# A change to a kernel

A Trainium2 kernel in Tile for eight cores. Each change is traced through the code before it is run; then its result is given, and at the end why.

## The inputs

From the reference program:

~~~python
kernel_name = 'mk_decoder_preln_d1_seqx_r4_874529'
~~~

The reference program's inputs, by name, type and shape, before any split over the cores:

~~~text
x: bfloat16 [2, 1024, 256]
ctx_1024: bfloat16 [2, 77, 256]
L0_attn_g1: bfloat16 [256]
L0_attn_Wq: bfloat16 [1024, 256]
L0_attn_Wkv: bfloat16 [128, 256]
L0_attn_Wout: bfloat16 [256, 1024]
L0_attn_g2: bfloat16 [256]
L0_xattn_W_q: bfloat16 [256, 256]
L0_xattn_b_q: bfloat16 [256]
L0_xattn_W_k: bfloat16 [256, 256]
L0_xattn_b_k: bfloat16 [256]
L0_xattn_W_v: bfloat16 [256, 256]
L0_xattn_b_v: bfloat16 [256]
L0_xattn_W_out: bfloat16 [256, 256]
L0_xattn_b_out: bfloat16 [256]
L0_ffn_w_router: bfloat16 [256, 4]
L0_ffn_w_v: bfloat16 [4, 256, 2048]
L0_ffn_w_proj: bfloat16 [4, 1024, 256]
~~~

## The kernel

This version passes the check below.

~~~python
import math
import concourse.bass as bass
import concourse.tile as tile
from concourse import masks, mybir
A = mybir.AluOpType
AF = mybir.ActivationFunctionType
BF = mybir.dt.bfloat16
F32 = mybir.dt.float32
X = mybir.AxisListType.X
EPS = 1e-5
def bc(ap, axis, n):
    sh = list(ap.shape)
    sh[axis] = n
    return ap.broadcast_to(sh)
def flat(ap):
    return ap.rearrange("p a b -> p (a b)")
def input_shard_spec():
    return {"x": ("core_a", None, None), "ctx_1024": ("core_a", None, None)}
def kernel(tc, ins, outs):
    nc = tc.nc
    out = outs[0]
    pid = nc.partition_id()
    j = nc.snap(pid % 4)
    x, ctx = ins["x"], ins["ctx_1024"]
    V, S, G, T = nc.vector, nc.scalar, nc.gpsimd, nc.tensor
    with tc.sbuf_pool(name="c", bufs=1) as c, tc.sbuf_pool(name="w", bufs=2) as w, \
            tc.psum_pool(name="ps", bufs=1) as ps:
        def bank(tag, dt=F32):
            n = 1024 if tag in "SV" else 512
            return ps.tile([128, n if dt == F32 else 2 * n], dt, name=tag, tag=tag, bufs=2 if tag == "S" else 1)
        S.preload_act_table_set("natural_log_exp_and_others")
        xo = c.tile([128, 2, 256], BF, name="xo")
        xk = c.tile([128, 8, 256], BF, name="xk")
        wq = c.tile([128, 8, 256], BF, name="wq")
        wkv = c.tile([128, 256], BF, name="wkv")
        g1 = c.tile([128, 2], BF, name="g1")
        xs = x[0].rearrange("(i j) d -> j i d", j=4)
        xsj = xs[bass.ds(j, 1)].rearrange("j (t p) d -> p (j t) d", p=128)
        xkv = x[0].rearrange("(k p) d -> p k d", p=128)
        sy = nc.sync
        nc.scalar.dma_start(out=wkv[:], in_=ins["L0_attn_Wkv"][:, :])
        nc.scalar.dma_start(out=wq[:], in_=ins["L0_attn_Wq"][:].rearrange("(m p) d -> p m d", p=128))
        sy.dma_start(out=xk[:, 0:4, :], in_=xkv[:, 0:4, :])
        sy.dma_start(out=xo[:], in_=xsj)
        sy.dma_start(out=g1[:], in_=ins["L0_attn_g1"][:].rearrange("(t p) -> p t", p=128))
        sy.dma_start(out=xk[:, 4:8, :], in_=xkv[:, 4:8, :])
        cx = c.tile([77, 256], BF, name="cx")
        sy.dma_start(out=cx[:], in_=ctx[0])
        wx = {}
        for n in ("k", "q", "v", "out"):
            wx[n] = c.tile([128, 2, 256], BF, name="wx" + n)
            sy.dma_start(out=wx[n][:], in_=ins["L0_xattn_W_" + n][:].rearrange("(t p) d -> p t d", p=128))
        wout = c.tile([128, 2, 1024], BF, name="wout")
        sy.dma_start(out=wout[:], in_=ins["L0_attn_Wout"][:].rearrange("(t p) d -> p t d", p=128))
        bq = c.tile([128, 2], BF, name="bq")
        sy.dma_start(out=bq[:], in_=ins["L0_xattn_b_q"][:].rearrange("(t p) -> p t", p=128))
        bk = c.tile([128, 2], BF, name="bk")
        sy.dma_start(out=bk[:], in_=ins["L0_xattn_b_k"][:].rearrange("(t p) -> p t", p=128))
        bvb = c.tile([77, 256], BF, name="bvb")
        sy.dma_start(out=bvb[:], in_=bc(ins["L0_xattn_b_v"][:].unsqueeze(0), 0, 77))
        g2b = c.tile([128, 256], BF, name="g2b")
        sy.dma_start(out=g2b[:], in_=bc(ins["L0_attn_g2"][:].unsqueeze(0), 0, 128))
        bob = c.tile([128, 256], BF, name="bob")
        sy.dma_start(out=bob[:], in_=bc(ins["L0_xattn_b_out"][:].unsqueeze(0), 0, 128))
        wr = c.tile([128, 2, 4], BF, name="wr")
        sy.dma_start(out=wr[:], in_=ins["L0_ffn_w_router"][:].rearrange("(t p) e -> p t e", p=128))
        wv, wp = [], []
        for e in range(4):
            t_ = c.tile([128, 2, 2048], BF, name=f"wv{e}")
            sy.dma_start(out=t_[:], in_=ins["L0_ffn_w_v"][e].rearrange("(t p) h -> p t h", p=128))
            wv.append(t_)
            t_ = c.tile([128, 8, 256], BF, name=f"wp{e}")
            sy.dma_start(out=t_[:], in_=ins["L0_ffn_w_proj"][e].rearrange("(t p) h -> p t h", p=128))
            wp.append(t_)
        zz = c.tile([128, 512], BF, name="zz")
        V.memset(zz[:], 0.0)
        pz = bank("Y")
        for _ in range(9):
            T.matmul(pz[:], lhsT=zz[:, 0:128], rhs=zz[:], start=True, stop=True)
        ident = c.tile([128, 128], BF, name="ident")
        masks.make_identity(nc, ident[:])
        epsb = c.tile([128, 1], F32, name="epsb")
        G.memset(epsb[:], EPS)
        eps2 = c.tile([128, 1], F32, name="eps2")
        G.memset(eps2[:], EPS * EPS)
        mhalf = c.tile([128, 1], F32, name="mhalf")
        G.memset(mhalf[:], -0.5)
        ln4 = c.tile([128, 1], F32, name="ln4")
        G.memset(ln4[:], math.log(4.0))
        tiny = c.tile([128, 1], F32, name="tiny")
        G.memset(tiny[:], 1e-37)
        B2 = c.tile([128, 128], BF, name="B2")
        G.memset(B2[:], 0.0)
        G.memset(B2[0:64, 0:64], 1.0)
        G.memset(B2[64:128, 64:128], 1.0)
        vaug = c.tile([128, 8, 65], BF, name="vaug")
        G.memset(vaug[:, :, 64:65], 1.0)
        jt = c.tile([128, 32], F32, name="jt")
        G.iota(jt[:], pattern=[[4, 32]], base=0, channel_multiplier=-1, allow_small_or_imprecise_dtypes=True)
        bm = c.tile([128, 8], BF, name="bm")
        G.memset(bm[:], 1.0)
        G.affine_select(out=bm[:], in_=bm[:], pattern=[[-16, 8]], compare_op=A.is_ge, fill=0.0, base=0, channel_multiplier=1)
        G.affine_select(out=bm[:], in_=bm[:], pattern=[[16, 8]], compare_op=A.is_ge, fill=0.0, base=15, channel_multiplier=-1)
        iota4 = c.tile([128, 4], F32, name="iota4")
        G.iota(iota4[:], pattern=[[1, 4]], base=0, channel_multiplier=0, allow_small_or_imprecise_dtypes=True)
        mask = c.tile([128, 32], BF, name="mask")
        thr = c.tile([128, 4, 32], F32, name="thr")
        for jj in range(4):
            V.tensor_scalar(thr[:, jj, :], jt[:], float(jj), 0.0, A.add, A.is_ge)
        V.tensor_copy(mask[:], flat(thr[:, bass.ds(j, 1), :]))
        ptiles = {}
        for d in range(4):
            ptiles[d] = [c.tile([128, 8, 128], BF, name=f"P{d}_{b}") for b in range(4 if d == 0 else 2)]
            for t_ in ptiles[d]:
                if d:
                    G.memset(t_[:, :, 0:32 * d], 0.0)
        lg = []
        for t in range(2):
            t_ = c.tile([128, 8], F32, name=f"lg{t}")
            G.memset(t_[:], -3.0e38)
            lg.append(t_)
        def stats(src_, mv):
            st = w.tile([128, 6], F32, name="st", bufs=4)
            V.bn_stats(st[:], src_)
            V.bn_aggr(mv, st[:])
        def rstd(dst, var):
            ve = w.tile([128, 1], F32, name="ve")
            V.tensor_scalar(ve[:], var, EPS, None, A.add)
            G.tensor_tensor(dst, ve[:], mhalf[:], A.pow)
        def cp(eng, d, s_):
            if eng is S:
                S.copy(d, s_)
            else:
                eng.tensor_copy(d, s_)
        mv = c.tile([128, 10, 2], F32, name="mv")
        rx = c.tile([128, 10], F32, name="rx")
        g1f = c.tile([128, 2], F32, name="g1f")
        xnT = c.tile([128, 2, 1024], BF, name="xnT")
        xoT = c.tile([128, 2, 256], BF, name="xoT")
        wkT = c.tile([128, 2, 2, 64], BF, name="wkT")
        wkvT = c.tile([128, 2, 128], BF, name="wkvT")
        wqT = c.tile([128, 2, 1024], BF, name="wqT")
        khT = c.tile([128, 1024], BF, name="khT")
        rk = c.tile([128, 8], F32, name="rk")
        qh = c.tile([128, 8, 256], BF, name="qh")
        woutT = c.tile([128, 8, 256], BF, name="woutT")
        def src(i):
            return xo[:, i, :] if i < 2 else xk[:, i - 2, :]
        def ln_group(grp, tag, eng):
            lo, hi = grp[0], grp[-1] + 1
            for i in grp:
                stats(src(i), mv[:, i, :])
            S.activation(rx[:, lo:hi], mv[:, lo:hi, 1], AF.Ln, bias=eps2[:], scale=1.0 + EPS)
            S.activation(rx[:, lo:hi], rx[:, lo:hi], AF.Exp, scale=-0.5)
            pt = bank(tag, BF)
            n_ = len(grp) * 128
            for k_, i in enumerate(grp):
                xn = w.tile([128, 256], BF, name="xn", bufs=4)
                V.tensor_scalar(xn[:], src(i), mv[:, i, 0:1], rx[:, i:i + 1], A.subtract, A.mult)
                for t in range(2):
                    o = t * n_ + k_ * 128
                    T.transpose(pt[:, o:o + 128], xn[:, t * 128:(t + 1) * 128], ident[:])
            d = xoT[:, :, lo * 128:hi * 128] if lo < 2 else xnT[:, :, (lo - 2) * 128:(hi - 2) * 128]
            cp(eng, d, pt[:, 0:2 * n_].rearrange("p (t q) -> p t q", t=2))
        def kv_group(grp, tk, tv):
            ksl = slice(grp * 512, (grp + 1) * 512)
            if tk == tv:
                b_ = bank(tk)
                pkT, pk = b_[:, 0:512], b_[:, 512:1024]
            else:
                pkT, pk = bank(tk)[:], bank(tv)[:]
            for n_ in range(4):
                kb = grp * 4 + n_
                for t in range(2):
                    T.matmul(pk[:, n_ * 128:(n_ + 1) * 128], lhsT=xnT[:, t, kb * 128:(kb + 1) * 128], rhs=wkvT[:, t, :],
                             start=(n_ == 0 and t == 0), stop=True, skip_group_check=True)
            for t in range(2):
                T.matmul(pkT, lhsT=wkT[:, t].rearrange("p a b -> p (a b)"), rhs=xnT[:, t, ksl], start=(t == 0), stop=(t == 1))
            pkv = pk.rearrange("p (n two d) -> p n two d", n=4, two=2)
            sq = w.tile([128, 4, 64], F32, name="sq")
            S.activation(sq[:], pkv[:, :, 0, :], AF.Square)
            S.copy(khT[:, ksl], pkT)
            rg = rk[:, grp * 4:grp * 4 + 4]
            V.tensor_reduce(rg, sq[:], X, A.add)
            V.tensor_scalar(rg, rg, 1e-24, None, A.max)
            S.activation(rg, rg, AF.Ln)
            S.activation(rg, rg, AF.Exp, scale=-0.5, bias=ln4[:])
            V.tensor_copy(vaug[:, grp * 4:grp * 4 + 4, 0:64], pkv[:, :, 1, :])
        def q_half(t, mh, tq, ssb):
            tok = slice(t * 128, (t + 1) * 128)
            pq = bank(tq)
            for m_ in range(4):
                m = mh * 4 + m_
                for tt in range(2):
                    T.matmul(pq[:, m_ * 128:(m_ + 1) * 128], lhsT=wqT[:, tt, m * 128:(m + 1) * 128],
                             rhs=xoT[:, tt, tok], start=(tt == 0 and m_ == 0), stop=True, skip_group_check=True)
            sq2 = w.tile([128, 512], BF, name="sq2")
            S.activation(sq2[:], pq[:, 0:512], AF.Square)
            T.matmul(ssb, lhsT=B2[:], rhs=sq2[:], start=True, stop=True)
            rq = w.tile([128, 512], F32, name="rq")
            S.activation(rq[:], ssb, AF.Ln, bias=tiny[:])
            S.activation(rq[:], rq[:], AF.Exp, scale=-0.5, bias=ln4[:])
            V.scalar_tensor_tensor(qh[:, mh * 4:mh * 4 + 4, tok], rq[:].rearrange("p (m q) -> p m q", m=4), 6.4e13,
                                   pq[:, 0:512].rearrange("p (m q) -> p m q", m=4), A.min, A.mult)
        V.tensor_copy(g1f[:], g1[:])
        ln_group((0,), "C", S)
        pw = bank("Y", BF)
        for t in range(2):
            T.transpose(pw[:, t * 128:(t + 1) * 128], wkv[:, t * 128:(t + 1) * 128], ident[:])
        for t in range(2):
            V.tensor_scalar(wkvT[:, t, :], pw[:, t * 128:(t + 1) * 128], g1f[:, t:t + 1], None, A.mult)
        for dup in range(2):
            G.tensor_copy(wkT[:, :, dup, :], wkvT[:, :, 0:64])
        ln_group((2, 3, 4, 5), "S", S)
        pw = bank("V", BF)
        for t in range(2):
            for m in range(8):
                T.transpose(pw[:, (t * 8 + m) * 128:(t * 8 + m + 1) * 128], wq[:, m, t * 128:(t + 1) * 128], ident[:])
            S.activation(wqT[:, t, :], pw[:, t * 1024:(t + 1) * 1024], AF.Copy, scale=g1f[:, t:t + 1])
        kv_group(0, "S", "S")
        ssb = bank("V")
        for mh in range(2):
            q_half(0, mh, "S", ssb[:, mh * 512:(mh + 1) * 512])
        cnt = {0: 0, 1: 0, 2: 0, 3: 0}
        def attention(t):
            on = c.tile([128, 16, 64], BF, name=f"on{t}")
            for mh in range(2):
                pv = bank("V")
                kbs = list(range(4 * t, 4 * t + 4)) + list(range(4 * t))
                for kb in kbs:
                    d = max(kb - 4 * t, 0)
                    lo = 32 * d
                    n_ = 128 - lo
                    sp = bank("S")
                    for par in range(2):
                        T.matmul(sp[:, par * 512:par * 512 + 4 * n_].rearrange("p (m q) -> p m q", m=4),
                                 lhsT=khT[par * 64:par * 64 + 64, kb * 128:(kb + 1) * 128],
                                 rhs=qh[par * 64:par * 64 + 64, mh * 4:mh * 4 + 4, t * 128 + lo:t * 128 + 128],
                                 start=True, stop=True)
                    P = ptiles[d][cnt[d] % len(ptiles[d])]
                    cnt[d] += 1
                    sv = sp[:].rearrange("p (a f) -> p a f", a=2)[:, :, 0:4 * n_]
                    S.activation(P[:, :, lo:128], sv if d == 0 else sv.rearrange("p a (m q) -> p a m q", m=4), AF.Exp,
                                 scale=rk[:, kb:kb + 1])
                    if kb >= 4 * t:
                        G.tensor_tensor(P[:, :, lo:lo + 32], P[:, :, lo:lo + 32], bc(mask[:].unsqueeze(1), 1, 8), A.mult)
                    for s_ in range(8):
                        o = (s_ // 4) * 512 + (s_ % 4) * 65
                        T.matmul(pv[:, o:o + 65], lhsT=P[:, s_, :], rhs=vaug[:, kb, :],
                                 start=(kb == kbs[0] and s_ % 4 == 0), stop=(kb == kbs[-1]), skip_group_check=True)
                pvv = pv[:].rearrange("p (a f) -> p a f", a=2)[:, :, 0:260].rearrange("p a (m d) -> p a m d", m=4)
                rl = w.tile([128, 2, 4], F32, name="rl")
                V.reciprocal(rl[:], pvv[:, :, :, 64])
                onv = on[:].rearrange("p (m a) d -> p a m d", a=2)
                for par in range(2):
                    V.tensor_tensor(onv[:, par, mh * 4:mh * 4 + 4, :], pvv[:, par, :, 0:64],
                                    bc(rl[:, par].unsqueeze(2), 2, 64), A.mult)
            return on
        ctxT = c.tile([128, 2, 77], BF, name="ctxT")
        kz = c.tile([128, 2, 8, 77], BF, name="kz")
        v2a = c.tile([77, 16, 17], BF, name="v2a")
        wT = {n: c.tile([128, 2, 256], BF, name="wT" + n) for n in ("k", "v", "q", "out")}
        def xprep():
            for a_ in ("k", "v"), ("q", "out"):
                pt = bank("Y", BF)
                for i_, n in enumerate(a_):
                    for t in range(2):
                        for o in range(2):
                            f = ((i_ * 2 + t) * 2 + o) * 128
                            T.transpose(pt[:, f:f + 128], wx[n][:, o, t * 128:(t + 1) * 128], ident[:])
                    V.tensor_copy(flat(wT[n][:]), pt[:, i_ * 512:(i_ + 1) * 512])
                if a_[0] == "k":
                    pt = bank("Y", BF)
                    for t in range(2):
                        T.transpose(pt[:, t * 128:t * 128 + 77], cx[:, t * 128:(t + 1) * 128], ident[:77, :77])
                    V.tensor_copy(ctxT[:], pt[:, 0:256].rearrange("p (t k) -> p t k", k=128)[:, :, 0:77])
                    pk = bank("Y")
                    for o in range(2):
                        for t in range(2):
                            T.matmul(pk[:, o * 77:(o + 1) * 77], lhsT=wT["k"][:, t, o * 128:(o + 1) * 128], rhs=ctxT[:, t, :],
                                     start=(o == 0 and t == 0), stop=True, skip_group_check=True)
                    for t in range(2):
                        T.matmul(pk[0:77, 256:512], lhsT=ctxT[:, t, :], rhs=wT["v"][:, t, :], start=False, stop=(t == 1),
                                 skip_group_check=True)
                    k2 = c.tile([128, 2, 77], BF, name="k2")
                    for o in range(2):
                        V.tensor_scalar(k2[:, o, :], pk[:, o * 77:(o + 1) * 77], bk[:, o:o + 1], None, A.add)
                    G.memset(v2a[:, :, 16:17], 1.0)
                    V.tensor_tensor(v2a[:, :, 0:16], pk[0:77, 256:512].rearrange("p (h d) -> p h d", d=16),
                                    bvb[:].rearrange("p (h d) -> p h d", d=16), A.add)
                    for o in range(2):
                        G.tensor_tensor(kz[:, o], bc(k2[:, o, :].unsqueeze(1), 1, 8), bc(bm[:].unsqueeze(2), 2, 77), A.mult)
            for h_ in range(2):
                pt = bank("Y", BF)
                for k_ in range(4):
                    for t in range(2):
                        f = (k_ * 2 + t) * 128
                        T.transpose(pt[:, f:f + 128], wout[:, t, (h_ * 4 + k_) * 128:(h_ * 4 + k_ + 1) * 128], ident[:])
                V.tensor_copy(flat(woutT[:, h_ * 4:h_ * 4 + 4, :]), pt[:])
        def ln_T(xsrc, dst):
            mvv = w.tile([128, 2], F32, name="mvv")
            stats(xsrc, mvv[:])
            r = w.tile([128, 1], F32, name="rr")
            rstd(r[:], mvv[:, 1:2])
            xn = w.tile([128, 256], BF, name="xn2")
            V.tensor_scalar(xn[:], xsrc, mvv[:, 0:1], r[:], A.subtract, A.mult)
            pt = bank("C", BF)
            for t in range(2):
                T.transpose(pt[:, t * 128:(t + 1) * 128], xn[:, t * 128:(t + 1) * 128], ident[:])
            V.tensor_copy(dst, pt[:, 0:256].rearrange("p (t q) -> p t q", t=2))
        x2 = c.tile([128, 2, 256], F32, name="x2")
        xnT3 = c.tile([128, 2, 2, 128], BF, name="xnT3")
        ohs = [c.tile([128, 4], F32, name=f"oh{t}") for t in range(2)]
        def chain(t, on):
            oT = w.tile([128, 8, 128], BF, name="oT")
            po = None
            for mh in range(2):
                pt = bank("CV"[mh], BF)
                for k_ in range(4):
                    kt = mh * 4 + k_
                    T.transpose(pt[:, k_ * 128:(k_ + 1) * 128], flat(on[:, 2 * kt:2 * kt + 2, :]), ident[:])
                V.tensor_copy(flat(oT[:, mh * 4:mh * 4 + 4, :]), pt[:, 0:512])
                if mh == 0:
                    po = bank("C")
                for k_ in range(4):
                    kt = mh * 4 + k_
                    T.matmul(po[:, 0:256], lhsT=oT[:, kt, :], rhs=woutT[:, kt, :], start=(kt == 0), stop=(kt == 7))
            mvv = w.tile([128, 2], F32, name="mvv")
            stats(po[:, 0:256], mvv[:])
            t1 = w.tile([128, 256], F32, name="t1")
            V.scalar_tensor_tensor(t1[:], po[:, 0:256], mvv[:, 0:1], g2b[:], A.subtract, A.mult)
            r = w.tile([128, 1], F32, name="rr")
            rstd(r[:], mvv[:, 1:2])
            x1 = w.tile([128, 256], F32, name="x1")
            V.scalar_tensor_tensor(x1[:], t1[:], r[:], xo[:, t, :], A.mult, A.add)
            x1b = w.tile([128, 256], F32, name="x1b")
            G.tensor_tensor(x1b[:], x1[:], bob[:], A.add)
            xnT2 = w.tile([128, 2, 128], BF, name="xnT2")
            ln_T(x1[:], xnT2[:])
            pq = bank("C")
            for o in range(2):
                for tt in range(2):
                    T.matmul(pq[:, o * 128:(o + 1) * 128], lhsT=wT["q"][:, tt, o * 128:(o + 1) * 128], rhs=xnT2[:, tt, :],
                             start=(o == 0 and tt == 0), stop=True, skip_group_check=True)
            q2T = w.tile([128, 2, 128], BF, name="q2T")
            for o in range(2):
                V.tensor_scalar(q2T[:, o, :], pq[:, o * 128:(o + 1) * 128], bq[:, o:o + 1], None, A.add)
            P2 = w.tile([77, 16, 128], BF, name="P2")
            g = 4 if t == 0 else 8
            for i_ in range(16 // g):
                sp = bank("YC"[i_ % 2] if t == 0 else "V")
                for h_ in range(g):
                    h = i_ * g + h_
                    T.matmul(sp[0:77, h_ * 128:(h_ + 1) * 128], lhsT=kz[:, h // 8, h % 8, :], rhs=q2T[:, h // 8, :],
                             start=(h_ % 4 == 0), stop=True, skip_group_check=True)
                S.activation(flat(P2[:, i_ * g:i_ * g + g, :]), sp[0:77, 0:g * 128], AF.Exp, scale=0.25)
            pv = bank("YC"[t])
            for h in range(16):
                T.matmul(pv[:, h * 17:(h + 1) * 17], lhsT=P2[:, h, :], rhs=v2a[:, h, :], start=(h == 0), stop=True,
                         skip_group_check=True)
            pvv = pv[:, 0:272].rearrange("p (h d) -> p h d", d=17)
            rl = w.tile([128, 16], F32, name="rl2")
            V.reciprocal(rl[:], pvv[:, :, 16])
            o2 = w.tile([128, 16, 16], BF, name="o2")
            V.tensor_tensor(o2[:], pvv[:, :, 0:16], bc(rl[:].unsqueeze(2), 2, 16), A.mult)
            o2T = w.tile([128, 2, 128], BF, name="o2T")
            pt = bank("C", BF)
            for q in range(2):
                T.transpose(pt[:, q * 128:(q + 1) * 128], flat(o2[:, 8 * q:8 * q + 8, :]), ident[:])
            V.tensor_copy(flat(o2T[:]), pt[:, 0:256])
            px = bank("C")
            for q in range(2):
                T.matmul(px[:, 0:256], lhsT=o2T[:, q, :], rhs=wT["out"][:, q, :], start=(q == 0), stop=(q == 1))
            V.tensor_tensor(x2[:, t, :], px[:, 0:256], x1b[:], A.add)
            ln_T(x2[:, t, :], xnT3[:, t])
            pl = bank("C")
            for tt in range(2):
                T.matmul(pl[:, 0:4], lhsT=xnT3[:, t, tt, :], rhs=wr[:, tt, :], start=(tt == 0), stop=(tt == 1))
            V.tensor_copy(lg[t][:, 0:4], pl[:, 0:4])
            mx = w.tile([128, 8], F32, name="mx")
            V.max(mx[:], lg[t][:])
            ix = w.tile([128, 8], mybir.dt.uint32, name="ix")
            V.max_index(ix[:], mx[:], lg[t][:])
            ixf = w.tile([128, 1], F32, name="ixf")
            V.tensor_copy(ixf[:], ix[:, 0:1])
            V.tensor_scalar(ohs[t][:], iota4[:], ixf[:], 0.5 if t == 0 else 1.0, A.is_equal, A.mult)
        y = c.tile([128, 2, 256], BF, name="y")
        def moe(t):
            tags = "SS" if t == 0 else "SSV"
            for e in range(4):
                hT = w.tile([128, 8, 128], BF, name="hT", bufs=3)
                for u in range(2):
                    pg = bank(tags[(2 * e + u) % len(tags)])
                    for half in range(2):
                        for n_ in range(4):
                            col = half * 1024 + (u * 4 + n_) * 128
                            for tt in range(2):
                                T.matmul(pg[:, half * 512 + n_ * 128:half * 512 + (n_ + 1) * 128],
                                         lhsT=wv[e][:, tt, col:col + 128], rhs=xnT3[:, t, tt, :],
                                         start=(n_ == 0 and tt == 0), stop=True, skip_group_check=True)
                    hv = flat(hT[:, u * 4:u * 4 + 4, :])
                    sg = w.tile([128, 512], BF, name="sg")
                    if t == 0:
                        th = w.tile([128, 512], BF, name="th")
                        S.activation(th[:], pg[:, 0:512], AF.Tanh, scale=0.5)
                        vb = w.tile([128, 512], BF, name="vb")
                        S.copy(vb[:], pg[:, 512:1024])
                        V.scalar_tensor_tensor(sg[:], th[:], 1.0, pg[:, 0:512], A.add, A.mult)
                        G.tensor_tensor(hv, vb[:], sg[:], A.mult)
                    else:
                        S.activation(sg[:], pg[:, 0:512], AF.Silu)
                        V.tensor_tensor(hv, pg[:, 512:1024], sg[:], A.mult)
                py = bank("Y")
                for k in range(8):
                    T.matmul(py[:, 0:256], lhsT=hT[:, k, :], rhs=wp[e][:, k, :], start=(k == 0), stop=(k == 7))
                V.scalar_tensor_tensor(y[:, t, :] if e == 3 else x2[:, t, :], py[:, 0:256], ohs[t][:, e:e + 1], x2[:, t, :],
                                       A.mult, A.add)
        on0 = attention(0)
        ln_group((1,), "C", V)
        ln_group((6, 7, 8, 9), "Y", V)
        kv_group(1, "C", "Y")
        for mh in range(2):
            ssb = bank("Y")
            q_half(1, mh, "C", ssb[:, 0:512])
        xprep()
        chain(0, on0)
        on1 = attention(1)
        chain(1, on1)
        moe(0)
        moe(1)
        every = c.tile([128, 8, 512], BF, name="every")
        with tc.collective(replica_groups=[list(range(8))], shared_outs=[every[:]], sems=1) as cc:
            (recv,) = cc.sems
            cc.remote_dma_broadcast_einops(every[:], flat(y[:]), remote_sem=recv, repeat="R p f -> S p R f")
            cc.wait_inc(recv, 16, acquire=[every[:]])
        ov = out[:].rearrange("b (t p j) d -> p b j t d", t=2, p=128, j=4)
        for b in range(2):
            for jj in range(4):
                nc.sync.dma_start(out=ov[:, b, jj], in_=every[:, b * 4 + jj, :].rearrange("p (t d) -> p t d", t=2))
~~~

## The check

Each version is built for the chip and then run in the instruction-level simulator with its race detector on. The run must end, and the outputs must be finite and agree with the reference within bounds. A version can fail by a data race, a semaphore race, a deadlock, NaN or inf, wrong values, a read of memory that it has not written, or a refusal by the build. The simulator fills memory that was never written with NaN and refuses most reads of bytes that still belong to an earlier tile. Tile gives a tile its slot at its first write; tiles of one tag take their slots in the order in which the code first writes them, while other ready work may be reordered; a deadlock over slots is found when the kernel is built.

## Change 1, to the kernel above

~~~diff
--- before.py
+++ after.py
@@ -38,11 +38,13 @@
         xsj = xs[bass.ds(j, 1)].rearrange("j (t p) d -> p (j t) d", p=128)
         xkv = x[0].rearrange("(k p) d -> p k d", p=128)
         sy = nc.sync
+        wqv = ins["L0_attn_Wq"][:].rearrange("(m p) d -> p m d", p=128)
+        nc.scalar.dma_start(out=xk[:, 0:4, :], in_=xkv[:, 0:4, :])
         nc.scalar.dma_start(out=wkv[:], in_=ins["L0_attn_Wkv"][:, :])
-        nc.scalar.dma_start(out=wq[:], in_=ins["L0_attn_Wq"][:].rearrange("(m p) d -> p m d", p=128))
-        sy.dma_start(out=xk[:, 0:4, :], in_=xkv[:, 0:4, :])
+        nc.scalar.dma_start(out=wq[:, 0:4, :], in_=wqv[:, 0:4, :])
         sy.dma_start(out=xo[:], in_=xsj)
         sy.dma_start(out=g1[:], in_=ins["L0_attn_g1"][:].rearrange("(t p) -> p t", p=128))
+        sy.dma_start(out=wq[:, 4:8, :], in_=wqv[:, 4:8, :])
         sy.dma_start(out=xk[:, 4:8, :], in_=xkv[:, 4:8, :])
         cx = c.tile([77, 256], BF, name="cx")
         sy.dma_start(out=cx[:], in_=ctx[0])
@@ -74,9 +76,10 @@
             wp.append(t_)
         zz = c.tile([128, 512], BF, name="zz")
         V.memset(zz[:], 0.0)
-        pz = bank("Y")
-        for _ in range(9):
-            T.matmul(pz[:], lhsT=zz[:, 0:128], rhs=zz[:], start=True, stop=True)
+        def idle(dst, n, cols=256):
+            for _ in range(n):
+                T.matmul(dst[:, 0:cols], lhsT=zz[:, 0:128], rhs=zz[:, 0:cols], start=True, stop=True)
+        idle(bank("Y"), 6, 512)
         ident = c.tile([128, 128], BF, name="ident")
         masks.make_identity(nc, ident[:])
         epsb = c.tile([128, 1], F32, name="epsb")
@@ -89,6 +92,14 @@
         G.memset(ln4[:], math.log(4.0))
         tiny = c.tile([128, 1], F32, name="tiny")
         G.memset(tiny[:], 1e-37)
+        sel = c.tile([128, 2], BF, name="sel")
+        G.memset(sel[:], 0.0)
+        G.memset(sel[0:64, 0:1], 1.0)
+        G.memset(sel[64:128, 1:2], 1.0)
+        E16 = c.tile([16, 1024], BF, name="E16")
+        G.memset(E16[:], 1.0)
+        G.affine_select(out=E16[:], in_=E16[:], pattern=[[1, 1024]], compare_op=A.is_ge, fill=0.0, base=0, channel_multiplier=-64)
+        G.affine_select(out=E16[:], in_=E16[:], pattern=[[-1, 1024]], compare_op=A.is_ge, fill=0.0, base=63, channel_multiplier=64)
         B2 = c.tile([128, 128], BF, name="B2")
         G.memset(B2[:], 0.0)
         G.memset(B2[0:64, 0:64], 1.0)
@@ -137,7 +148,6 @@
         g1f = c.tile([128, 2], F32, name="g1f")
         xnT = c.tile([128, 2, 1024], BF, name="xnT")
         xoT = c.tile([128, 2, 256], BF, name="xoT")
-        wkT = c.tile([128, 2, 2, 64], BF, name="wkT")
         wkvT = c.tile([128, 2, 128], BF, name="wkvT")
         wqT = c.tile([128, 2, 1024], BF, name="wqT")
         khT = c.tile([128, 1024], BF, name="khT")
@@ -146,10 +156,11 @@
         woutT = c.tile([128, 8, 256], BF, name="woutT")
         def src(i):
             return xo[:, i, :] if i < 2 else xk[:, i - 2, :]
+        def ln_stats(grp):
+            for i in grp:
+                stats(src(i), mv[:, i, :])
         def ln_group(grp, tag, eng):
             lo, hi = grp[0], grp[-1] + 1
-            for i in grp:
-                stats(src(i), mv[:, i, :])
             S.activation(rx[:, lo:hi], mv[:, lo:hi, 1], AF.Ln, bias=eps2[:], scale=1.0 + EPS)
             S.activation(rx[:, lo:hi], rx[:, lo:hi], AF.Exp, scale=-0.5)
             pt = bank(tag, BF)
@@ -162,30 +173,38 @@
                     T.transpose(pt[:, o:o + 128], xn[:, t * 128:(t + 1) * 128], ident[:])
             d = xoT[:, :, lo * 128:hi * 128] if lo < 2 else xnT[:, :, (lo - 2) * 128:(hi - 2) * 128]
             cp(eng, d, pt[:, 0:2 * n_].rearrange("p (t q) -> p t q", t=2))
-        def kv_group(grp, tk, tv):
-            ksl = slice(grp * 512, (grp + 1) * 512)
-            if tk == tv:
-                b_ = bank(tk)
-                pkT, pk = b_[:, 0:512], b_[:, 512:1024]
-            else:
-                pkT, pk = bank(tk)[:], bank(tv)[:]
+        def kv_group(grp, tv, tk, first):
+            pk = bank(tv)[:, 0:512]
             for n_ in range(4):
                 kb = grp * 4 + n_
                 for t in range(2):
                     T.matmul(pk[:, n_ * 128:(n_ + 1) * 128], lhsT=xnT[:, t, kb * 128:(kb + 1) * 128], rhs=wkvT[:, t, :],
                              start=(n_ == 0 and t == 0), stop=True, skip_group_check=True)
-            for t in range(2):
-                T.matmul(pkT, lhsT=wkT[:, t].rearrange("p a b -> p (a b)"), rhs=xnT[:, t, ksl], start=(t == 0), stop=(t == 1))
             pkv = pk.rearrange("p (n two d) -> p n two d", n=4, two=2)
             sq = w.tile([128, 4, 64], F32, name="sq")
-            S.activation(sq[:], pkv[:, :, 0, :], AF.Square)
-            S.copy(khT[:, ksl], pkT)
+            kh = w.tile([128, 4, 2, 64], BF, name="kh")
             rg = rk[:, grp * 4:grp * 4 + 4]
+            if first:
+                S.activation(sq[:], pkv[:, :, 0, :], AF.Square)
+            else:
+                V.tensor_copy(kh[:, :, 0, :], pkv[:, :, 0, :])
+                V.tensor_copy(vaug[:, grp * 4:grp * 4 + 4, 0:64], pkv[:, :, 1, :])
+                G.tensor_tensor(sq[:], kh[:, :, 0, :], kh[:, :, 0, :], A.mult)
             V.tensor_reduce(rg, sq[:], X, A.add)
             V.tensor_scalar(rg, rg, 1e-24, None, A.max)
             S.activation(rg, rg, AF.Ln)
             S.activation(rg, rg, AF.Exp, scale=-0.5, bias=ln4[:])
-            V.tensor_copy(vaug[:, grp * 4:grp * 4 + 4, 0:64], pkv[:, :, 1, :])
+            if first:
+                for dup in range(2):
+                    V.tensor_tensor(kh[:, :, dup, :], pkv[:, :, 0, :], bc(rg.unsqueeze(2), 2, 64), A.mult)
+                S.copy(vaug[:, grp * 4:grp * 4 + 4, 0:64], pkv[:, :, 1, :])
+            else:
+                G.tensor_tensor(kh[:, :, 1, :], kh[:, :, 0, :], bc(rg.unsqueeze(2), 2, 64), A.mult)
+                G.tensor_copy(kh[:, :, 0, :], kh[:, :, 1, :])
+            pt = bank(tk, BF)
+            for n_ in range(4):
+                T.transpose(pt[:, n_ * 128:(n_ + 1) * 128], flat(kh[:, n_]), ident[:])
+            cp(S if first else V, khT[:, grp * 512:(grp + 1) * 512], pt[:, 0:512])
         def q_half(t, mh, tq, ssb):
             tok = slice(t * 128, (t + 1) * 128)
             pq = bank(tq)
@@ -202,25 +221,66 @@
             S.activation(rq[:], rq[:], AF.Exp, scale=-0.5, bias=ln4[:])
             V.scalar_tensor_tensor(qh[:, mh * 4:mh * 4 + 4, tok], rq[:].rearrange("p (m q) -> p m q", m=4), 6.4e13,
                                    pq[:, 0:512].rearrange("p (m q) -> p m q", m=4), A.min, A.mult)
+        def q_late():
+            tok = slice(128, 256)
+            qr = w.tile([128, 8, 128], BF, name="qr")
+            ss = w.tile([128, 16], F32, name="ssq")
+            for mh in range(2):
+                pq = bank("CY"[mh])
+                for m_ in range(4):
+                    m = mh * 4 + m_
+                    for tt in range(2):
+                        T.matmul(pq[:, m_ * 128:(m_ + 1) * 128], lhsT=wqT[:, tt, m * 128:(m + 1) * 128],
+                                 rhs=xoT[:, tt, tok], start=(tt == 0 and m_ == 0), stop=True, skip_group_check=True)
+                V.tensor_copy(flat(qr[:, mh * 4:mh * 4 + 4, :]), pq[:])
+                sq2 = w.tile([128, 4, 128], BF, name="sq2")
+                G.tensor_tensor(sq2[:], qr[:, mh * 4:mh * 4 + 4, :], qr[:, mh * 4:mh * 4 + 4, :], A.mult)
+                pss = bank("CY"[mh])
+                for m_ in range(4):
+                    T.matmul(pss[:, 2 * m_:2 * m_ + 2], lhsT=sq2[:, m_, :], rhs=sel[:], start=(m_ == 0), stop=True,
+                             skip_group_check=True)
+                V.tensor_scalar(ss[:, mh * 8:mh * 8 + 8], pss[:, 0:8], 1e-24 / 256.0, None, A.max)
+            S.activation(ss[:], ss[:], AF.Ln)
+            rqb = w.tile([128, 16], BF, name="rqb")
+            S.activation(rqb[:], ss[:], AF.Exp, scale=-0.5, bias=ln4[:])
+            prt = bank("C", BF)
+            T.transpose(prt[0:16, 0:128], rqb[:], ident[:])
+            rT = w.tile([16, 128], BF, name="rT")
+            V.tensor_copy(rT[:], prt[0:16, 0:128])
+            for mh in range(2):
+                pr = bank("CY"[mh])
+                for m_ in range(4):
+                    m = mh * 4 + m_
+                    T.matmul(pr[:, m_ * 128:(m_ + 1) * 128], lhsT=E16[:, m * 128:(m + 1) * 128],
+                             rhs=rT[:], start=(m_ == 0), stop=True, skip_group_check=True)
+                V.tensor_tensor(qh[:, mh * 4:mh * 4 + 4, tok], pr[:].rearrange("p (m q) -> p m q", m=4),
+                                qr[:, mh * 4:mh * 4 + 4, :], A.mult)
+        ln_stats((2, 3, 4, 5))
+        ln_stats((0,))
+        ln_group((0,), "C", S)
         V.tensor_copy(g1f[:], g1[:])
-        ln_group((0,), "C", S)
         pw = bank("Y", BF)
         for t in range(2):
             T.transpose(pw[:, t * 128:(t + 1) * 128], wkv[:, t * 128:(t + 1) * 128], ident[:])
         for t in range(2):
             V.tensor_scalar(wkvT[:, t, :], pw[:, t * 128:(t + 1) * 128], g1f[:, t:t + 1], None, A.mult)
-        for dup in range(2):
-            G.tensor_copy(wkT[:, :, dup, :], wkvT[:, :, 0:64])
         ln_group((2, 3, 4, 5), "S", S)
         pw = bank("V", BF)
-        for t in range(2):
-            for m in range(8):
-                T.transpose(pw[:, (t * 8 + m) * 128:(t * 8 + m + 1) * 128], wq[:, m, t * 128:(t + 1) * 128], ident[:])
-            S.activation(wqT[:, t, :], pw[:, t * 1024:(t + 1) * 1024], AF.Copy, scale=g1f[:, t:t + 1])
-        kv_group(0, "S", "S")
+        for mh in range(2):
+            for t in range(2):
+                f = (mh * 2 + t) * 512
+                for m_ in range(4):
+                    T.transpose(pw[:, f + m_ * 128:f + (m_ + 1) * 128], wq[:, mh * 4 + m_, t * 128:(t + 1) * 128], ident[:])
+                if t == 0:
+                    S.activation(wqT[:, t, mh * 512:(mh + 1) * 512], pw[:, f:f + 512], AF.Copy, scale=g1f[:, t:t + 1])
+                else:
+                    V.tensor_scalar(wqT[:, t, mh * 512:(mh + 1) * 512], pw[:, f:f + 512], g1f[:, t:t + 1], None, A.mult)
+        idle(bank("Y"), 8)
+        kv_group(0, "S", "C", True)
         ssb = bank("V")
         for mh in range(2):
             q_half(0, mh, "S", ssb[:, mh * 512:(mh + 1) * 512])
+        idle(bank("Y"), 8)
         cnt = {0: 0, 1: 0, 2: 0, 3: 0}
         def attention(t):
             on = c.tile([128, 16, 64], BF, name=f"on{t}")
@@ -237,11 +297,11 @@
                                  lhsT=khT[par * 64:par * 64 + 64, kb * 128:(kb + 1) * 128],
                                  rhs=qh[par * 64:par * 64 + 64, mh * 4:mh * 4 + 4, t * 128 + lo:t * 128 + 128],
                                  start=True, stop=True)
+                    T.matmul(pv[:, 260:512], lhsT=zz[:, 0:128], rhs=zz[:, 0:252], start=False, stop=False, skip_group_check=True)
                     P = ptiles[d][cnt[d] % len(ptiles[d])]
                     cnt[d] += 1
                     sv = sp[:].rearrange("p (a f) -> p a f", a=2)[:, :, 0:4 * n_]
-                    S.activation(P[:, :, lo:128], sv if d == 0 else sv.rearrange("p a (m q) -> p a m q", m=4), AF.Exp,
-                                 scale=rk[:, kb:kb + 1])
+                    S.activation(P[:, :, lo:128], sv if d == 0 else sv.rearrange("p a (m q) -> p a m q", m=4), AF.Exp)
                     if kb >= 4 * t:
                         G.tensor_tensor(P[:, :, lo:lo + 32], P[:, :, lo:lo + 32], bc(mask[:].unsqueeze(1), 1, 8), A.mult)
                     for s_ in range(8):
@@ -406,7 +466,9 @@
                         vb = w.tile([128, 512], BF, name="vb")
                         S.copy(vb[:], pg[:, 512:1024])
                         V.scalar_tensor_tensor(sg[:], th[:], 1.0, pg[:, 0:512], A.add, A.mult)
-                        G.tensor_tensor(hv, vb[:], sg[:], A.mult)
+                        for hf in range(2):
+                            hs = slice(hf * 256, hf * 256 + 256)
+                            G.tensor_tensor(hv[:, hs], vb[:, hs], sg[:, hs], A.mult)
                     else:
                         S.activation(sg[:], pg[:, 0:512], AF.Silu)
                         V.tensor_tensor(hv, pg[:, 512:1024], sg[:], A.mult)
@@ -416,12 +478,11 @@
                 V.scalar_tensor_tensor(y[:, t, :] if e == 3 else x2[:, t, :], py[:, 0:256], ohs[t][:, e:e + 1], x2[:, t, :],
                                        A.mult, A.add)
         on0 = attention(0)
+        ln_stats((1, 6, 7, 8, 9))
         ln_group((1,), "C", V)
         ln_group((6, 7, 8, 9), "Y", V)
-        kv_group(1, "C", "Y")
-        for mh in range(2):
-            ssb = bank("Y")
-            q_half(1, mh, "C", ssb[:, 0:512])
+        kv_group(1, "C", "Y", False)
+        q_late()
         xprep()
         chain(0, on0)
         on1 = attention(1)
~~~

### Trace

1. Hunks in order.
   - Loads: `xk[:, 0:4]` moves to the scalar queue; `wq` is split into 0:4 (scalar) and 4:8 (sync).
   - `pz` becomes `idle(dst, n, cols)`, writing PSUM tag Y.
   - New constants `sel` [128,2] and `E16` [16,1024].
   - `wkT` is removed.
   - `ln_stats` is taken out of `ln_group`.
   - `kv_group` scales k by `rg` into `kh` [128,4,2,64], then transposes it into `khT` (tags S/C and C/Y).
   - `q_late` replaces `q_half(1, ...)`, using tags C and Y and new tiles `qr`, `ssq`, `rqb`, `rT`.
   - `wq` transposes are reordered in the V tile.
   - Two `idle(bank("Y"), 8)` calls are added.
   - `attention` gets a filler matmul into `pv[:, 260:512]` and loses `scale=rk`.
   - The `moe` multiply on G is split in two.

2. Loads. `xk` 0:4 and 4:8, and `wq` 0:4 and 4:8, cover every row once. `wqv` is the same rearrange as before. Every later reader follows these writes in the code, so Tile draws the waits. Closed by `sy.dma_start(out=wq[:, 4:8, :], in_=wqv[:, 4:8, :])`.

3. `idle`. The first call has cols 512: output [128,512] fp32 is one 2 KiB bank, and `zz` is memset beforehand. The later calls write 256 columns with `start=True`. Could a never-read Y tile block the next Y tile? Its only accessors are its matmuls, which depend on `zz` alone, so its release follows them. Y order is idle, `pw`, idle, idle, `ln_group` (6..9), and each earlier Y tile has its last reader written before the next first write. No cycle.

4. Constants. `sel` column 0 is 1 on partitions 0..63 and column 1 on 64..127. `E16[p, col]` survives where col − 64p ≥ 0 and 63 − col + 64p ≥ 0, i.e. col in [64p, 64p+63]. For p=0 that is 0..63; for p=15, 960..1023. All of it is GpSimd work on SBUF.

5. `ln_stats`. Calls are (2,3,4,5), (0,), then (1,6,7,8,9), so all ten indices of `mv` are covered. `ln_group((0,))`, (2..5), (1,) and (6..9) each come after their statistics. `st` rotates over four slots and each is consumed at once by `bn_aggr`. `g1f` now follows `ln_group((0,))` but still precedes `wkvT`. Closed.

6. `wq` transposes. f = (mh*2+t)*512: 0, 512, 1024, 1536 in 2-byte slots, i.e. bytes 0, 1024, 2048, 3072. mh=0 uses the first bank, mh=1 the second. The block at f holds m = mh*4..mh*4+3, and the destination `wqT[:, t, mh*512:(mh+1)*512]` matches. S reads t=0 and V reads t=1 from one bank while PE writes the other half: is that a bank conflict? The Trainium skill's PSUM page says two engines on one bank and quadrant collide even for disjoint columns, so they must be ordered; Tile's bank-level tracker serializes such pairs within a tensor. Closed for the printed code, since `pw` is one tile.

7. `kv_group(0, "S", "C", True)`. `pk` is the first bank of an S tile; four blocks of 128 columns are filled, the first matmul having `start=True`, and later blocks find cleared bits. S squares k, V reduces, `rg` = 4/norm. V writes `kh[:, :, dup, :]` for dup 0 and 1 from one PSUM input and one SBUF input, which is legal. S copies v into `vaug`. `flat(kh[:, n_])` is [128,128]; its transpose puts dup 0 on partitions 0..63 and dup 1 on 64..127, the layout that `khT[par * 64:...]` reads. `pt` on C comes after the `ln_group((0,))` C tile was read. `khT` 0:512 is written whole.

8. `kv_group(1, "C", "Y", False)`: here the signature is (tv, tk), so `pk` is C and `pt` is Y. V evacuates k and v, and G touches only `kh`, `sq` and `rg`, all SBUF. `kh[:, :, 1, :]` is scaled from half 0, then half 0 is copied from half 1: ordered by the tile dependencies. `khT` 512:1024 is written. `wkT` has no remaining reader.

9. `q_late`. mh=0: `pq` on C is copied to `qr`, G squares, `pss` takes C after that copy; mh=1 does the same on Y. Output column 2m_+par holds the sum for head half par, and `ss[:, mh*8:...]` gives column 2m+par. The transpose yields `rT` partition 2m+par. For m=7, `E16[:, 896:1024]` selects partition 14 for output rows 0..63 and 15 for 64..127: correct. Contraction over 16 partitions matches on both sides. The clamp 1e-24/256 gives 4/sqrt(3.9e-27) = 6.4e13, the old cap. `sq2` is 512 bf16 per partition in both uses of its tag. The C and Y slots are each read out by V before reuse.

10. Scores. Before: (k·q̂)·rk in the Exp scale. Now k·rk is already in `khT`, and Exp has no scale: the same product. Extra rounding: `rqb` in bf16 is about 0.2% or less of a score bounded near 16, so at most about 0.03 in the exponent and normally much less; part of it cancels in the softmax division.

11. Filler: `T.matmul(pv[:, 260:512], lhsT=zz[:, 0:128], rhs=zz[:, 0:252], start=False, ...)`. Shape is 252 columns, inside the first bank. On the first kb it is the first write of the `pv` tile, ahead of the `start=True` at s_=0. For t=0, mh=0 the previous V tile is `ssb`, whose bank 0 was fully written with `start=True`, so the bits of 260..511 are set. By the Trainium skill's PSUM page, a matmul without first_mm adds where the bit is set: stale finite value plus zero. Does that reach a result? s_=0 then clears the whole bank's bits and overwrites 0:65; s_=1..3 overwrite up to 260. The reader slices `[:, :, 0:260]`, so columns 260..511 are never read.

12. Middle trip: for kb=1 the filler finds cleared bits and writes zeros; from kb=2 it adds zero. It never sets `start`, so the partial sums in 0:260 keep their bits. On the last kb it precedes the `stop=True` group on the same engine. The remaining question is whether the simulator counts the first accumulate as a read of an old tile's bytes. The printed code shows it only as a matmul output, and no operand reads those columns. This stays a risk and is not shown to be a fault.

13. `moe`: hs is 0:256 then 256:512, the whole of `hv`.

14. Space. Roughly 183 KiB before; growth is E16 2 KiB, `kh` 2 KiB, `qr` 4 KiB and small tiles, near 9 KiB in all, so about 192 KiB against 208 KiB. PSUM: S 4, V 2, C 1, Y 1 = 8 banks, unchanged.

15. Weighing. No order, shape or value fault was found. The riskiest access is the filler's accumulate onto a fresh `pv`; values are protected by `start=(kb == kbs[0] and s_ % 4 == 0)` following it and by the 0:260 slice. If a failure comes, it should be a stale-read refusal there. The forecast is a pass.

Verdict before the run: it passes the check (chance of passing: 66 in 100).

### Result

The version read memory that it had not written, or went out of bounds.

~~~text
concourse.bass_interp.WorkerFailure: Worker process crashed during simulation: 1 (exit code 1), 2 (exit code 1), 3 (exit code 1), 4 (exit code 1), 5 (exit code 1), 6 (exit code 1), 7 (exit code 1), 8 (exit code 1)
Worker 1 raised RuntimeError: Attempt to read data for psum tensor V_422 (id: 13) accessed memory that's potentially conflicting with
- V_367 (line 30, id: 9)
(The other workers' errors are in this exception's `raised`, and on stderr.)
~~~

## Trying a fix

The message says that a read for tile `V_422` met bytes still belonging to `V_367`, both of tag V. The likely pair is `pv = bank("V")` in `attention(0)` and `ssb = bank("V")` before it. The `q_half` matmuls filled `ssb` with `start=True`, leaving its written-bits set. The new filler into `pv[:, 260:512]` is the first write of `pv` and has `start=False`, so it adds to the old tile's bytes: a read-modify-write. Steps 11 and 12 saw this access but left it as a risk; the `start=True` at `s_ == 0` comes too late. The filler's first write must overwrite. Setting `start` there on the first `kb` of each `mh` supplies that and keeps every filler; skipping or moving it would lose or displace one. The `idle` calls already have `start=True`.

~~~diff
--- before.py
+++ after.py
@@ -298,5 +298,5 @@
                                  rhs=qh[par * 64:par * 64 + 64, mh * 4:mh * 4 + 4, t * 128 + lo:t * 128 + 128],
                                  start=True, stop=True)
-                    T.matmul(pv[:, 260:512], lhsT=zz[:, 0:128], rhs=zz[:, 0:252], start=False, stop=False, skip_group_check=True)
+                    T.matmul(pv[:, 260:512], lhsT=zz[:, 0:128], rhs=zz[:, 0:252], start=(kb == kbs[0]), stop=False, skip_group_check=True)
                     P = ptiles[d][cnt[d] % len(ptiles[d])]
                     cnt[d] += 1
~~~

On the first `kb` the filler overwrites, and the `s_ == 0` matmul then clears the bank's bits again before any sum is open. On the second `kb` the filler finds clear bits and writes zeros; later ones add zero to them. No sum in columns 0 to 259 is cleared. Space and tile order stay as they were. The remaining risk is a hidden value fault, from the bf16 rounding of `kh` and `rqb` reaching the router's choice. Chance of passing: 86 in 100.

The patched version passed the check.

The run confirms that a filler which overwrites on the first `kb` clears the refusal, and that the outputs stay within the bounds with the added bf16 roundings; the patched version was not run on a chip. The patch cures the fault: the first filler no longer adds to an earlier tile's bytes. It adds no order and gives up no filler or other part of the change. No other printed place needs the same mend.

## Why change 1 failed

The Trainium skill's PSUM page decides: a matmul without first_mm adds where the written-bit is set. Before the change, `pv`'s first write in each bank had `start=True`, so later columns found clear bits.

On a chip the sum of stale value and zero would land in columns that `[:, :, 0:260]` never reads, and the later start clears the bits. By the code and that page only the checker objects (not run on a chip).

The trace in hindsight. Step 12 went wrong: "The printed code shows it only as a matmul output, and no operand reads those columns." It assumed that only an input operand or a later slice counts as a read. Step 11 had already derived that the filler "adds", and an add reads its destination. The check's text refuses a read of an earlier tile's bytes, so the two together gave the failure: the filler precedes the s_=0 start in program order on TensorE, and nothing else writes those columns in between.

Step 11 asked whether the value reaches a result, which settles the chip's numbers and not the checker's rule. Step 15 named the right access but closed it with a start that comes too late.

Step 10 counted only `rqb` as extra rounding. `q_late` also rounds `qr` to bf16 before scaling it, and `kv_group(1, ...)` rounds `kh` twice, so its figure of 0.03 is not a bound on the whole; the passing run shows only that the outputs stayed within the bounds.

No step named a second fault, and the patched version, with only the filler's `start` changed, showed none.

To carry over. When a matmul with `start=False` is added to a PSUM tile, check whether it can run before the tile's first `start=True` in that bank and those quadrants; if the bits are still set there from earlier use of the slot, the matmul reads the earlier bytes, even where the result is never used.
